# A change to a kernel

A Trainium2 kernel in raw Bass for eight cores. Each change is traced through the code before it is run; then its result is given, and at the end why.

## The inputs

From the reference program:

~~~python
kernel_name = 'mk_adaln_d1_jaxref_1024_45a2c3'
~~~

The reference program's inputs, by name, type and shape, before any split over the cores:

~~~text
L0_attn_X: float32 [8, 2048, 1024]
L0_attn_Wq: float32 [1024, 1024]
L0_attn_Wk: float32 [1024, 1024]
L0_attn_Wv: float32 [1024, 1024]
L0_attn_W_G: float32 [1024, 1024]
L0_attn_W_O: float32 [1024, 1024]
L0_ffn_W1: float32 [1024, 4096]
L0_ffn_b1: float32 [4096]
L0_ffn_quantum_phases: float32 [4096]
L0_ffn_quantum_weights_real: float32 [4096]
L0_ffn_quantum_weights_imag: float32 [4096]
L0_ffn_W2: float32 [4096, 1024]
L0_ffn_b2: float32 [1024]
L0_c: float32 [8, 1024]
L0_wmod: float32 [1024, 6144]
~~~

## The kernel

This version passes the check below. Parts that the changes do not touch are left out, as marked.

~~~python
import numpy as np
import ml_dtypes
from contextlib import ExitStack
import concourse.bass as bass
import concourse.mybir as mybir
from concourse.bass_utils import run_bass_kernel_spmd
F32 = mybir.dt.float32
BF16 = mybir.dt.bfloat16
AF = mybir.ActivationFunctionType
ALU = mybir.AluOpType
AX = mybir.AxisListType
S, D, H, DH = 2048, 1024, 8, 128
# ... lines 13 to 19 left out
GAMMA_C = [float(g ** 128) for g in GAMMAS]
# ... lines 21 to 32 left out
STREAM = [("ca", dk) for dk in range(8)] + [("sa", dk) for dk in range(8)]
# ... lines 34 to 37 left out
ITEM = {key: i for i, key in enumerate(STREAM)}
MODSEG = {"sa": 0, "ca": 1, "ga": 2, "sb": 3, "cb": 4, "gb": 5}
COLUMN = {key: i for i, key in enumerate([(nm, k) for nm in ("ga", "sb", "cb", "gb") for k in range(8)])}
def stream_table():
    slot, nth, behind = [], [], {}
    count, last = [0] * 8, [None] * 8
# ... lines 44 to 50 left out
        last[s] = i
    return slot, nth, behind
def row_slot_table():
    place = {}
    for k in range(8):
        place[("ga", k)] = k
        place[("wo", k)] = k if k < 4 else k + 4
    for nm in ("sb", "cb"):
        for k in range(8):
            place[(nm, k)] = (0, 1, 8, 9)[k % 4]
    for k in range(8):
        place[("gb", k)] = (2, 3, 0, 1)[k % 4]
    table, count = {}, [0] * 12
    for key, slot in place.items():
# ... lines 65 to 70 stand in the diff
    return (first if j < 8 else second), (j % 8) // 4, j % 4
HT_STEP = [[], [], [], [], [], [], [0, 1, 2], [3, 4, 5, 6, 7]]
MOD_STEP = [[], [], [0], [1], [2, 3], [4], [5, 6], [7]]
def bank_table():
    order = [("hT", 0, dk) for dk in range(8)] + [("vg", 0, j) for j in range(16)]
    first = len(order)
    for t in range(NT):
        for j in range(16 if t > 0 else 0):
            order.append(("vg", t, j))
        for s in range(8):
            n = 8 * t + s
            order.append(("q", n))
# ... lines 83 to 87 left out
    for fk in range(32):
# ... lines 89 to 100 left out
    table, count = {}, [0] * 8
# ... lines 102 to 106 left out
def build_program():
# ... lines 108 to 113 left out
    Wo_h = nc.dram_tensor("L0_attn_W_O", [D, D], F32, kind="ExternalInput").ap()
# ... lines 115 to 117 left out
    b2_h = nc.dram_tensor("L0_ffn_b2", [1, D], F32, kind="ExternalInput").ap()
    c_h = nc.dram_tensor("c_row", [1, D], F32, kind="ExternalInput").ap()
    wmT_h = nc.dram_tensor("wmod_T", [6 * D, D], F32, kind="ExternalInput").ap()
# ... lines 121 to 124 left out
    x2_h = nc.dram_tensor("x2_scratch", [S, D], F32).ap()
    out_h = nc.dram_tensor("OUT", [S, D], F32, kind="ExternalOutput").ap()
    BASE = 16512
    def at(name, off, shape, dtype=F32):
        return nc.alloc_sbuf_tensor_at(name, shape, dtype, offset=BASE + off)
# ... lines 130 to 134 left out
    wo = at("wo", 65536, [128, 8, 1024], BF16)
    v_sb = at("v_sb", 81920, [128, 4, 1024], BF16)
    g_sb = at("g_sb", 90112, [128, 4, 1024], BF16)
    gT = [at(f"gT{i}", 98304 + 8192 * i, [128, 8, 512], BF16) for i in range(2)]
# ... lines 139 to 143 left out
    A = 131072
# ... lines 145 to 154 left out
    gated = [at(f"gated{i}", A + 27648 + 1024 * i, [128, 4, 128], BF16) for i in range(3)]
# ... lines 156 to 159 left out
    hpre = at("hpre", 172032, [128, 4, 1024], BF16)
    slots = [at("slot0", 180224, [128, 1024]), at("slot1", 184320, [128, 1024]),
             at("slot2", 122880, [128, 1024]), at("slot3", 126976, [128, 1024])]
    slots += [at(f"slot{4 + i}", A + 8192 + 4096 * i, [128, 1024]) for i in range(4)]
# ... lines 164 to 166 left out
    rows += [at(f"row{8 + i}", 172032 + 4096 * i, [128, 1024]) for i in range(2)]
    rows += [at(f"row{10 + i}", 163840 + 4096 * i, [128, 1024]) for i in range(2)]
# ... lines 169 to 175 stand in the diff
    ga = at("ga", 198656, [128, 1024])
    u_b = [at(f"u{i}", 202752 + 1024 * i, [128, 512], BF16) for i in range(2)]
    t_b = [at(f"t{i}", 204800 + 2048 * i, [128, 512]) for i in range(2)]
    C = 208896
    id_bf = at("id_bf_sb", C, [128, 128], BF16)
    ones = at("ones_sb", C + 256, [128, 128])
    vecs = at("vecs_sb", C + 768, [128, 128])
    cols = at("cols_sb", C + 2592, [128, 17])
    sa_c = at("sa_c", C + 1376, [128, 8])
    ca_c = at("ca_c", C + 1408, [128, 8])
    sb_c = at("sb_c", C + 1440, [128, 8])
    cb_c = at("cb_c", C + 1472, [128, 8])
# ... lines 188 to 191 left out
    keep = at("keep_sb", C + 2688, [128, 128])
    mvA = at("mvA", C + 1984, [128, 4, 2])
    stdA = at("stdA", C + 2016, [128, 4])
    rstdA = at("rstdA", C + 2048, [128, 4])
    st6w = at("st6w", C + 2080, [128, 2, 6])
    mv2 = at("mv2", C + 2144, [128, 16, 2])
    std2 = at("std2", C + 2272, [128, 16])
    rstd2 = at("rstd2", C + 2336, [128, 16])
    ss = at("ss", C + 2400, [128, 2, 4])
    gstd = at("gstd", C + 2432, [128, 2, 4])
    grs = at("grs", C + 2464, [128, 2, 4])
# ... lines 203 to 215 stand in the diff
            return ctx.enter_context(nc.semaphore(name))
        psum = [ctx.enter_context(nc.psum_tensor(f"pb{i}", [128, 512], F32)) for i in range(8)]
# ... lines 218 to 222 left out
        s_b2 = sem("s_b2_loaded")
# ... lines 224 to 226 left out
        s_x0 = [sem(f"s_x0_{c}_loaded") for c in range(4)]
# ... lines 228 to 231 left out
        s_ld = [sem(f"s_slot{i}_loaded") for i in range(8)]
        s_cons = sem("s_stream_item_used")
# ... lines 234 to 236 left out
        s_wvf = [sem(f"s_wvf{k}_loaded") for k in range(8)]
# ... lines 238 to 241 left out
        s_lr = [sem(f"s_row{i}_loaded") for i in range(12)]
# ... lines 243 to 248 left out
        s_v = sem("s_dve_chain")
# ... lines 250 to 258 left out
        s_wg = [sem(f"s_wg{k}_loaded") for k in range(8)]
        s_wqk = [sem(f"s_wqk_head{h}_loaded") for h in range(8)]
        s_w1 = [sem(f"s_w1q{q}_loaded") for q in range(4)]
        s_w2 = [sem(f"s_w2q{q}_loaded") for q in range(4)]
# ... lines 263 to 267 left out
        s_m3 = sem("s_m123_ready")
        s_m4 = sem("s_m4_ready")
        s_mb = sem("s_mb_cast")
        s_mp = sem("s_mp_cast")
        s_av = sem("s_av_mm")
# ... lines 273 to 286 stand in the diff
            b, u = banks[key]
            eng.wait_ge(s_full[b], u + 1)
        def wait_copied(eng, key):
            b, u = banks[key]
            eng.wait_ge(s_free[b], u + 1)
        def bank(key):
            return psum[banks[key][0]]
        def sem_full(key):
            return s_full[banks[key][0]]
        def sem_copied(key):
            return s_free[banks[key][0]]
# ... lines 298 to 303 stand in the diff
                    dst = slots[slot_of[i]]
                    if kind in MODSEG:
                        src = wmT_h[MODSEG[kind] * 1024 + k * 128:MODSEG[kind] * 1024 + (k + 1) * 128, :]
                    elif kind == "x":
# ... lines 308 to 314 stand in the diff
                    sync.dma_start(dst[:, :], src).then_inc(s_ld[slot_of[i]], 16)
                def res_load(n):
# ... lines 317 to 327 stand in the diff
                    if n < 32:
                        wait_copied(sync, ("wo", e // 8, e % 8))
                        dst = x2_h[rows, cs]
# ... lines 331 to 339 stand in the diff
                        last = ("x", 4 * tt + c) if tt < 4 else ("x2", 4 * (tt - 4) + c)
                        sync.wait_ge(s_cons, ITEM[last] + 1)
# ... lines 342 to 347 stand in the diff
                    sync.dma_start_transpose(
                        gT[(n // 8) % 2][:, n % 8, :].rearrange("p (c d) -> p c d", c=4),
                        gated[n % 3][:, :, :].rearrange("p c d -> p (c d)")).then_inc(s_gtr[n % 3], 16)
# ... lines 351 to 368 left out
                for n in range(3):
                    res_load(n)
# ... lines 371 to 373 left out
                    issue(("x", 8 + c))
                for n in range(2, 8):
# ... lines 376 to 381 stand in the diff
                        gated_transposed(6 + g)
                    res_store(g)
# ... lines 384 to 409 left out
                for t in range(NT):
# ... lines 411 to 413 left out
                    for m in range(8):
                        if t < 3 and m == 0:
# ... lines 416 to 423 stand in the diff
                    for dst, src in ((wq, Wq_h), (wk, Wk_h)):
                        gpsimd.dma_start(dst[:, h, :, :], src[h * 128:(h + 1) * 128, :]
                                         ).then_inc(s_wqk[h], 16)
                def centre_right(k):
                    gpsimd.wait_ge(s_vm, k + 1)
                    gpsimd.tensor_tensor(wv[:, k, 512:1024].rearrange("p (h d) -> p h d", h=4),
                                         wvf[k][:, 512:1024].rearrange("p (h d) -> p h d", h=4),
                                         vmean[:, k, 4:8].unsqueeze(2).to_broadcast([128, 4, 128]),
                                         ALU.add).then_inc(s_wvp, 1)
                def row_load(nm, k):
                    slot, _ = row_of[(nm, k)]
                    if nm in MODSEG:
                        src = wmT_h[MODSEG[nm] * 1024 + k * 128:MODSEG[nm] * 1024 + (k + 1) * 128, :]
                    else:
                        src = Wo_h[k * 128:(k + 1) * 128, :]
                    gpsimd.dma_start(rows[slot][:, :], src).then_inc(s_lr[slot], 16)
# ... lines 440 to 477 left out
                for k in range(2):
                    gpsimd.wait_ge(s_wod, WO_ORDER.index(k) + 1)
# ... lines 480 to 494 left out
                wait_full(gpsimd, ("wo", 1, 7))
# ... lines 496 to 502 left out
                    row_load("gb", k)
# ... lines 504 to 510 stand in the diff
                    w1_block(2, h)
                for h in range(8):
                    wait_full(gpsimd, ("w1", 0, h) if h > 0 else ("k", 31))
                    w1_block(3, h)
                gpsimd.wait_ge(s_gated, 32)
# ... lines 516 to 521 stand in the diff
                    w2_block(1, f)
                wait_full(gpsimd, ("wo", 3, 7))
# ... lines 524 to 529 left out
            def _(tensor):
                pos = [0]
# ... lines 532 to 538 left out
                def transposes_h(tt, dk):
                    p = take(("hT", tt, dk))
                    if dk == 0:
                        tensor.wait_ge(s_cons, ITEM[("x", 4 * tt + 3)] + 1)
                    for c in range(4):
                        mm = tensor.matmul(p[:, c * 128:(c + 1) * 128], hpre[:, c, dk * 128:(dk + 1) * 128],
                                           id_bf[:, :], start=True, stop=True)
                    mm.then_inc(sem_full(("hT", tt, dk)), 1)
                def first_transposes():
                    p = [take(("hT", 0, dk)) for dk in range(8)]
                    for c in range(4):
                        tensor.wait_ge(s_x0n, c + 1)
                        for dk in range(8):
# ... lines 552 to 554 left out
                            if c == 3:
                                mm.then_inc(sem_full(("hT", 0, dk)), 1)
                def first_g():
# ... lines 558 to 572 left out
                    for j in range(8):
# ... lines 574 to 577 left out
                        mm.then_inc(sem_full(("vg", 0, j)), 1)
                def first_v():
                    p = {}
                    for dk in range(8):
# ... lines 582 to 587 left out
                        for j in range(8, 16):
# ... lines 589 to 594 left out
                            if dk == 7:
                                mm.then_inc(sem_full(("vg", 0, j)), 1)
# ... lines 597 to 604 left out
                def vg(t, j):
# ... lines 606 to 617 left out
                    mm.then_inc(sem_full(("vg", t, j)), 1)
                def proj(name, wt, n):
# ... lines 620 to 623 left out
                    for dk in range(8):
                        mm = tensor.matmul(p[:, :], wt[:, h, dk, :], hT_of(t)[:, dk, :],
                                           start=(dk == 0), stop=(dk == 7))
                    mm.then_inc(sem_full((name, n)), 1)
                def skt(n):
# ... lines 629 to 638 left out
                    for c in range(4):
                        mm = tensor.matmul(psum[3][:, c * 128:(c + 1) * 128], k[:, c, :], q[:, c, :],
                                           start=True, stop=True)
                    mm.then_inc(s_sc, 1)
                    if n > 0:
                        tensor.wait_ge(s_ktm, n)
                    for c in range(4):
# ... lines 646 to 653 stand in the diff
                            wait_copied(tensor, ("vg", 0, j))
                    if n > 0:
                        if n <= 24:
                            tensor.wait_ge(s_m4, n)
                        else:
                            tensor.wait_ge(s_m3, n)
                    for c in range(4 if n < 24 else 3):
                        mm = tensor.matmul(psum[5][:, c * 128:(c + 1) * 128], ktm[n % 2][:, c, :],
                                           v_sb[:, c, h * 128:(h + 1) * 128], start=True, stop=True)
                    mm.then_inc(s_kv, 1)
                def av(n):
# ... lines 665 to 670 left out
                    if n >= 2:
                        tensor.wait_ge(s_gated, n - 1)
                    for c in range(4):
                        out = p[:, c * 128:(c + 1) * 128]
                        cross = t > 0 or c > 0
                        mm = tensor.matmul(out, abuf[n % 2][:, c, :], v_sb[:, c, h * 128:(h + 1) * 128],
                                           start=True, stop=not cross)
                        if cross:
                            st = mp[:, h, :] if c == 0 else mb[:, c - 1, :]
                            mm = tensor.matmul(out, qring[n % 3][:, c, :], st, start=False, stop=True)
                    mm.then_inc(s_av, 1)
                def out_proj(t, g):
# ... lines 683 to 690 stand in the diff
                        mm = tensor.matmul(p[:, :], gT[t % 2][:, h, c * 128:(c + 1) * 128],
                                           wo[:, h, half * 512:(half + 1) * 512],
                                           start=(h == 0), stop=(h == 7))
                    mm.then_inc(sem_full(("wo", t, g)), 1)
                def tail(t, j):
# ... lines 696 to 706 stand in the diff
                        mm = tensor.matmul(p[:, :], act[:, fk, c * 128:(c + 1) * 128],
                                           w2[fk // 8][:, fk % 8, half * 512:(half + 1) * 512],
                                           start=(first and fk == fks[0]), stop=(last and fk == fks[-1]))
                    return mm
                tensor.wait_ge(s_crow, 16)
                tensor.wait_ge(s_ones, 1)
                for half in range(2):
                    tensor.matmul(psum[6 + half][:, :], ones[0:1, :], c_row[:, half * 512:(half + 1) * 512],
# ... lines 715 to 720 left out
                for t in range(NT):
# ... lines 722 to 726 left out
                    for s in range(8):
                        n = 8 * t + s
                        proj("q", wq, n)
                        if s >= 2 and t > 0:
# ... lines 731 to 736 stand in the diff
                        if s >= 1:
                            kv(n - 1)
# ... lines 739 to 742 left out
                for t in range(NT):
                    for fk in range(32):
# ... lines 745 to 752 left out
                        for dk in range(8):
                            if fk == 0:
                                tensor.wait_ge(s_h2, 8 * (t + 2) + dk + 1)
                            mm = tensor.matmul(p[:, :], w1[q][:, dk, f * 128:(f + 1) * 128], hT0[:, dk, :],
                                               start=(dk == 0), stop=(dk == 7))
                        mm.then_inc(sem_full(("w1", t, fk)), 1)
                        if t == 0 and 10 <= fk < 18:
                            out_proj(3, fk - 10)
                            if fk == 17:
# ... lines 762 to 767 stand in the diff
                        down = []
                        for q in (0, 1):
# ... lines 770 to 775 left out
                        for m in range(8):
                            for q in (2, 3):
# ... lines 778 to 780 left out
                                mm = w2_part(down[m], m, range(8 * q, 8 * q + 8), False, q == 3)
                            mm.then_inc(sem_full(("w2", 0, m)), 1)
                    else:
                        for m in range(8):
                            p = take(("w2", t, m))
                            for q in range(4):
                                if m == 0:
# ... lines 788 to 794 stand in the diff
                    key = ("hT", tt, dk)
                    wait_full(scalar, key)
                    scalar.activation(hT_of(tt)[:, dk, :], bank(key)[:, :], AF.Identity,
                                      bias=sa_c[:, dk:dk + 1], scale=ca_c[:, dk:dk + 1]
                                      ).then_inc(sem_copied(key), 1)
                def modulate(tt, dk):
# ... lines 801 to 806 left out
                    scalar.activation(hT_of(tt)[:, dk, :], hT_of(tt)[:, dk, :], AF.Identity,
                                      bias=bi[:, dk:dk + 1], scale=sc[:, dk:dk + 1]).then_inc(s_h2, 1)
# ... lines 809 to 813 left out
                def first_modulate(dk):
                    scalar.wait_ge(s_cons, ITEM[("sa", dk)] + 1)
                    scalar.wait_ge(s_hc, dk + 1)
                    scalar.activation(hT0[:, dk, :], hT0[:, dk, :], AF.Identity,
                                      bias=sa_c[:, dk:dk + 1], scale=ca_c[:, dk:dk + 1]).then_inc(s_h0, 1)
# ... lines 819 to 829 left out
                def vg_copy(t, j):
                    w, half, c = vg_kind(t, j)
                    key = ("vg", t, j)
                    if t > 0 and j == 8:
                        scalar.wait_ge(s_gated, 8 * t)
                    wait_full(scalar, key)
                    dst = v_sb if w == "v" else g_sb
                    scalar.activation(dst[:, c, half * 512:(half + 1) * 512], bank(key)[:, :],
                                      AF.Copy if w == "v" else AF.Silu).then_inc(sem_copied(key), 1)
                def k_copy(n):
                    key = ("k", n)
# ... lines 841 to 846 stand in the diff
                                      scale=cols[:, n % 8:n % 8 + 1]).then_inc(s_ktm, 1)
                def squares(n):
                    p = psum[6 + n % 2]
# ... lines 850 to 855 left out
                    scalar.activation(gstd[:, n % 2, :], ss[:, n % 2, :], AF.Sqrt,
                                      bias=cols[:, 9 + n % 8:10 + n % 8], scale=1.0 / 128.0
                                      ).then_inc(s_gstd, 1)
                def m4_cast(n):
                    h = n % 8
                    scalar.wait_ge(s_m4, n + 1)
                    scalar.activation(mp[:, h, :], mst[:, h, :], AF.Copy, scale=GAMMA_C[h]
                                      ).then_inc(s_mp, 1)
                def m_cast(n):
                    scalar.wait_ge(s_m3, n + 1)
                    scalar.activation(mb[:, :, :], chain[n % 2][:, :, :], AF.Copy,
                                      scale=GAMMA_C[n % 8]).then_inc(s_mb, 1)
                def ln_std(b):
                    scalar.wait_ge(s_lnv, b)
                    scalar.activation(stdA[:, :], mvA[:, :, 1], AF.Sqrt, bias=cols[:, 8:9]
                                      ).then_inc(s_lns, 1)
                def ln2_std(t):
                    scalar.wait_ge(s_l2v, 4 * (t + 1))
                    scalar.activation(std2[:, 4 * t:4 * t + 4], mv2[:, 4 * t:4 * t + 4, 1], AF.Sqrt,
                                      bias=cols[:, 8:9]).then_inc(s_l2s, 1)
                def tail_before(t, j):
# ... lines 877 to 882 stand in the diff
                        squares(n0 + 6)
                        if t < 3:
                            m4_cast(n0 + 6)
                    elif j == 3:
                        squares(n0 + 7)
                        if t < 3:
                            m4_cast(n0 + 7)
# ... lines 890 to 895 stand in the diff
                scalar.dma_start(vecs[:, :], vec_h).then_inc(s_vecs, 16)
                scalar.dma_start(keep[:, :], cst_h["keep"]).then_inc(s_keep, 16)
                for half in range(2):
                    scalar.wait_ge(s_crm, half + 1)
                    scalar.activation(silu_r[:, half * 512:(half + 1) * 512], psum[6 + half][:, :], AF.Silu
                                      ).then_inc(s_silu, 1)
                scalar.wait_ge(s_cols, 16)
                for c in range(4):
                    scalar.wait_ge(s_x0v, c + 1)
                    scalar.activation(stdA[:, c:c + 1], mvA[:, c, 1:2], AF.Sqrt, bias=cols[:, 8:9]
# ... lines 906 to 922 left out
                for t in range(NT):
# ... lines 924 to 935 left out
                    for s in range(8):
# ... lines 937 to 942 stand in the diff
                            squares(n - 2)
                            if t < 3:
                                m4_cast(n - 2)
                        if t > 0:
# ... lines 947 to 952 stand in the diff
                            for dk in HT_STEP[s]:
# ... lines 954 to 958 left out
                for t in range(NT):
                    for fk in range(32):
# ... lines 961 to 968 left out
                        scalar.activation(u_b[n % 2][:, :], bank(key)[:, :], AF.Sin,
                                          bias=be_c[:, fk:fk + 1], scale=0.1).then_inc(s_sin, 1)
# ... lines 971 to 978 left out
            def _(vector):
# ... lines 980 to 984 left out
                def loaded(key):
                    i = ITEM[key]
                    vector.wait_ge(s_ld[slot_of[i]], 16 * (nth_of[i] + 1))
# ... lines 988 to 1018 left out
                def ln_stats(srcs, part=range(4)):
                    for c in part:
                        x = srcs(c)
                        vector.bn_stats(st6[:, c, 0, :], x[:, 0:512])
                        op = vector.bn_stats(st6[:, c, 1, :], x[:, 512:1024])
                    if 3 not in part:
                        return
                    after(op)
                    for c in range(4):
                        op = vector.bn_aggr(mvA[:, c, :], st6[:, c, :, :])
                    op.then_inc(s_lnv, 1)
                def ln_normalise(b, srcs, used, part=range(4)):
                    if 0 in part:
                        vector.wait_ge(s_lns, b)
                        after(vector.reciprocal(rstdA[:, :], stdA[:, :]))
                        if b <= 2:
                            wait_full(vector, ("hT", b - 1, 7))
                    for c in part:
                        if b == 3:
                            vector.wait_ge(s_tr[c], 16)
                        vector.tensor_scalar(hpre[:, c, :], srcs(c)[:, :], mvA[:, c, 0:1], rstdA[:, c:c + 1],
                                             ALU.subtract, ALU.mult).then_inc(used, 1)
# ... lines 1041 to 1043 left out
                def ln2_normalise(t, c):
# ... lines 1045 to 1047 left out
                    vector.tensor_scalar(hpre[:, c, :], x[:, :], mv2[:, i, 0:1], rstd2[:, i:i + 1],
                                         ALU.subtract, ALU.mult).then_inc(s_cons, 1)
# ... lines 1050 to 1055 left out
                def first_normalise(c):
                    vector.wait_ge(s_x0s, c + 1)
                    after(vector.reciprocal(rstdA[:, c:c + 1], stdA[:, c:c + 1]))
                    vector.tensor_scalar(hpre[:, c, :], x0[c][:, :], mvA[:, c, 0:1], rstdA[:, c:c + 1],
                                         ALU.subtract, ALU.mult).then_inc(s_x0n, 1)
                def first_column(name, dk, dst):
                    x = loaded((name, dk))
                    vector.scalar_tensor_tensor(x[:, :], x[:, :], 1.0, silu_r[:, :], ALU.mult, ALU.mult,
                                                accum_out=dst[:, dk:dk + 1]).then_inc(s_cons, 1)
                    vector.wait_ge(s_cons, ITEM[(name, dk)] + 1)
# ... lines 1066 to 1077 left out
                def mod_column(nm, k, dst):
                    x = row_loaded(nm, k)
                    vector.scalar_tensor_tensor(x[:, :], x[:, :], 1.0, silu_r[:, :], ALU.mult, ALU.mult,
                                                accum_out=dst[:, k:k + 1]).then_inc(s_col, 1)
                def clamp_column(nm, col, dg):
# ... lines 1083 to 1087 left out
                    vector.tensor_mul(dg[:, :, :], id_bf[:, :].unsqueeze(1).to_broadcast([128, 8, 128]),
                                      col[:, :].unsqueeze(2).to_broadcast([128, 8, 128])).then_inc(s_diag, 1)
                def wo_scale(k):
                    x = row_loaded("wo", k)
                    vector.tensor_mul(wo[:, k, :], x[:, :], ga[:, :]).then_inc(s_wod, 1)
                def wv_means(k):
# ... lines 1094 to 1097 left out
                    vector.tensor_scalar(mean, mean, -1.0 / 128.0, None, ALU.mult).then_inc(s_vm, 1)
# ... lines 1099 to 1110 left out
                def second_modulate(dk):
                    key = ("hT", 1, dk)
                    wait_full(vector, key)
                    vector.tensor_scalar(hT1[:, dk, :], bank(key)[:, :], ca_c[:, dk:dk + 1], sa_c[:, dk:dk + 1],
                                         ALU.mult, ALU.add).then_inc(sem_copied(key), 1)
# ... lines 1116 to 1128 left out
                def states(n):
# ... lines 1130 to 1136 left out
                    for c in range(4 if t < 3 else 3):
                        dst = ch[:, c, :] if c < 3 else mst[:, h, :]
# ... lines 1139 to 1141 left out
                        else:
                            src = mst[:, h, :] if c == 0 else ch[:, c - 1, :]
                            op = vector.scalar_tensor_tensor(dst, src, GAMMA_C[h], kv, ALU.mult, ALU.add)
                        if c < 2:
                            after(op)
                        elif c == 2:
                            op.then_inc(s_m3, 1)
                            if t < 3:
                                vector.wait_ge(s_m3, n + 1)
                        else:
                            op.then_inc(s_m4, 1)
                def gate(n):
# ... lines 1154 to 1161 stand in the diff
                                                         grs[:, n % 2, c:c + 1],
                                                         g_sb[:, c, h * 128:(h + 1) * 128],
                                                         ALU.mult, ALU.mult)
# ... lines 1165 to 1173 stand in the diff
                    if g % 2 == 1:
                        after(op)
                        vector.bn_aggr(mv2[:, 4 * t + g // 2, :], st6w[:, :, :]).then_inc(s_l2v, 1)
                def tail(t, j):
                    n0 = 8 * t
                    if j == 0:
                        mask(n0 + 7)
                        if t >= 1:
                            ln2_reciprocal(t - 1)
                    elif j == 1:
                        states(n0 + 7)
# ... lines 1185 to 1187 left out
                def from_stream(t):
                    return lambda c: loaded(("x", 4 * t + c))
                def in_slots(t):
                    return lambda c: slots[slot_of[ITEM[("x", 4 * t + c)]]]
# ... lines 1192 to 1215 left out
                for t in range(NT):
                    for j in range(16 if t > 0 else 0):
# ... lines 1218 to 1232 left out
                        if t == 2:
                            if j == 6:
# ... lines 1235 to 1237 left out
                                ln_normalise(3, in_slots(3), s_cons)
                        if t == 3 and j == 6:
# ... lines 1240 to 1245 left out
                                ln2_normalise(0, c)
                            for k in range(6):
# ... lines 1248 to 1253 stand in the diff
                            states(n - 1)
                        if s >= 2:
# ... lines 1256 to 1269 stand in the diff
                            mod_column("cb", s // 2, cb_c)
                        if t == 3 and s in (1, 3):
                            mod_column("gb", 6 + s // 2, gb_c)
                for t in range(NT):
                    if t == 2:
                        ln2_reciprocal(3)
                    for fk in range(32):
# ... lines 1277 to 1279 left out
                        tb = t_b[n % 2]
# ... lines 1281 to 1283 left out
                        vector.scalar_tensor_tensor(tb[:, :], u_b[n % 2][:, :], ap_c[:, fk:fk + 1],
                                                    bank(key)[:, :], ALU.mult, ALU.add
                                                    ).then_inc(sem_copied(key), 1)
                        wait_copied(vector, key)
                        vector.tensor_scalar(act[:, fk, :], tb[:, :], b1_c[:, fk:fk + 1], 0.0,
                                             ALU.add, ALU.max).then_inc(s_act, 1)
                        if t == 0 and 10 <= fk < 18:
                            residual(3, fk - 10)
                        if t == 0 and fk == 4:
# ... lines 1293 to 1299 stand in the diff
                        if 1 <= t < 3 and fk in (20, 22, 24, 26):
                            ln2_normalise(t + 1, (fk - 20) // 2)
# ... lines 1302 to 1311 stand in the diff
                        wait_copied(vector, key)
                        vector.tensor_add(xr[:, :], xr[:, :], tb[:, :]).then_inc(s_outr, 1)
# ... lines 1314 to 1348 left out
~~~

## The check

Each version is built for the chip and then run in the instruction-level simulator with its race detector on. The run must end, and the outputs must be finite and agree with the reference within bounds. A version can fail by a data race, a semaphore race, a deadlock, NaN or inf, wrong values, a read of memory that it has not written, or a refusal by the build. The simulator fills memory that was never written with NaN and refuses most reads of bytes that still belong to an earlier tile. The race detector takes semaphore waits and drains, with what follows from them, as order. Queue order serves between TensorE's matmuls and transposes, except in the row-tile case below; on another engine it does not order a compute instruction's write after an earlier compute instruction's read, whatever the distance. It also counts as data races, when nothing orders them, two engines on one PSUM bank and 32-partition quadrant, reads included; two matmuls from different row tiles of one tiling mode into one bank and quadrant; and two Pool instructions in which different Q7 cores both read or both write the same 16 partitions, the cores being counted from each operand's start partition. A wait on an engine's compute instruction covers its earlier compute instructions. Most reads of SBUF or PSUM bytes last written under another tensor's name are refused, padding included.

## Change 1, to the kernel above

~~~diff
--- before.py
+++ after.py
@@ -65,6 +65,11 @@
         table[key] = (slot, count[slot])
         count[slot] += 1
     return table
+def xres_table():
+    place = [n % 5 if n < 32 else (n - 32) % 3 for n in range(64)]
+    return place, [place[:n].count(place[n]) for n in range(64)]
+GT_BY_PE = [n for n in range(32) if n // 8 in (0, 3)]
+GT_BY_DMA = [n for n in range(32) if n not in GT_BY_PE]
 WO_ORDER = (4, 5, 0, 1, 2, 3, 6, 7)
 def vg_kind(t, j):
     first, second = ("g", "v") if t == 0 else ("v", "g")
@@ -169,7 +174,7 @@
     wvf = [at(f"wvf{k}", 65536 + 4096 * k if k < 4 else 98304 + 4096 * (k - 4), [128, 1024])
            for k in range(8)]
     diag = [at("diag0", 77824, [128, 8, 128]), at("diag1", 194560, [128, 8, 128])]
-    xres = [at(f"xres{i}", 188416 + 2048 * i, [128, 512]) for i in range(3)]
+    xres = [at(f"xres{i}", 188416 + 2048 * i if i < 3 else 192512 + 2048 * i, [128, 512]) for i in range(5)]
     quant = at("quant", 188416, [128, 6, 96])
     gb = at("gb", 194560, [128, 1024])
     gbb2 = at("gbb2", 198656, [128, 1024])
@@ -203,13 +208,15 @@
     vmean = at("vmean", A + 31744, [128, 8, 8])
     gb_c = at("gb_c", C + 2496, [128, 8])
     sgn_c = at("sgn_c", C + 2528, [128, 8])
-    dummy = at("dummy", C + 2560, [128, 2])
+    dummy = at("dummy", C + 2560, [128, 8])
+    nmrA = dummy[:, 4:8]
     b1_c = vecs[:, 0:32]
     hbuf = [hT0, hT1]
     def hT_of(tt):
         return hbuf[tt % 2] if tt < 4 else hT0
     slot_of, nth_of, behind = stream_table()
     row_of = row_slot_table()
+    xr_of, xr_nth = xres_table()
     banks, order = bank_table()
     with ExitStack() as ctx:
         def sem(name):
@@ -273,14 +280,17 @@
         s_gsq = sem("s_gn_squares")
         s_gstd = sem("s_gn_std")
         s_gated = sem("s_gated_ready")
-        s_xl = [sem(f"s_xres{i}_loaded") for i in range(3)]
-        s_st = [sem(f"s_xres{i}_stored") for i in range(3)]
+        s_xl = [sem(f"s_xres{i}_loaded") for i in range(5)]
+        s_st = [sem(f"s_xres{i}_stored") for i in range(5)]
+        s_nmr = sem("s_ln_offset_ready")
         s_l2v = sem("s_ln2_var_ready")
         s_l2s = sem("s_ln2_std_ready")
         s_sin = sem("s_sin_ready")
         s_act = sem("s_act_ready")
         s_outr = sem("s_out_ready")
         s_tr = [sem(f"s_hpre{c}_transposed") for c in range(4)]
+        s_gtp = sem("s_gated_transposed_mm")
+        s_gtc = sem("s_gated_transposed_copied")
         s_gtr = [sem(f"s_gated{i}_transposed") for i in range(3)]
         s_h2 = sem("s_h_modulated_in_place")
         def wait_full(eng, key):
@@ -298,6 +308,8 @@
         with nc.Block("blk") as blk:
             @blk.sync
             def _(sync):
+                def stored(n):
+                    sync.wait_ge(s_st[xr_of[n]], 16 * (xr_nth[n] + 1))
                 def issue(key):
                     kind, k = key
                     i = ITEM[key]
@@ -308,7 +320,7 @@
                         src = X_h[k * 128:(k + 1) * 128, :]
                     else:
                         for e in (2 * k, 2 * k + 1):
-                            sync.wait_ge(s_st[e % 3], 16 * (e // 3 + 1))
+                            stored(e)
                         src = x2_h[k * 128:(k + 1) * 128, :]
                     if i in behind:
                         sync.wait_ge(s_cons, behind[i] + 1)
@@ -317,11 +329,11 @@
                     e = n % 32
                     rows, cs = slice((e // 2) * 128, (e // 2 + 1) * 128), slice((e % 2) * 512, (e % 2 + 1) * 512)
                     if n >= 32:
-                        sync.wait_ge(s_st[e % 3], 16 * (e // 3 + 1))
+                        stored(e)
                         src = x2_h[rows, cs]
                     else:
                         src = X_h[rows, cs]
-                    sync.dma_start(xres[n % 3][:, :], src).then_inc(s_xl[n % 3], 16)
+                    sync.dma_start(xres[xr_of[n]][:, :], src).then_inc(s_xl[xr_of[n]], 16)
                 def res_store(n):
                     e = n % 32
                     rows, cs = slice((e // 2) * 128, (e // 2 + 1) * 128), slice((e % 2) * 512, (e % 2 + 1) * 512)
@@ -331,9 +343,17 @@
                     else:
                         sync.wait_ge(s_outr, e + 1)
                         dst = out_h[rows, cs]
-                    sync.dma_start(dst, xres[n % 3][:, :]).then_inc(s_st[n % 3], 16)
-                    if 3 <= n + 2 < 64:
-                        sync.wait_ge(s_st[(n - 1) % 3], 16 * ((n - 1) // 3 + 1))
+                    sync.dma_start(dst, xres[xr_of[n]][:, :]).then_inc(s_st[xr_of[n]], 16)
+                    if 5 <= n + 3 < 32:
+                        stored(n - 2)
+                        res_load(n + 3)
+                    elif n == 31:
+                        for m in (30, 31, 27):
+                            stored(m)
+                        for m in range(32, 35):
+                            res_load(m)
+                    elif 35 <= n + 2 < 64:
+                        stored(n - 1)
                         res_load(n + 2)
                 def transposed(tt):
                     for c in range(4):
@@ -342,6 +362,8 @@
                         sync.dma_start_transpose(hT_of(tt)[:, :, c * 128:(c + 1) * 128], hpre[:, c, :]
                                                  ).then_inc(s_tr[c], 16)
                 def gated_transposed(n):
+                    if n not in GT_BY_DMA:
+                        return
                     sync.wait_ge(s_gated, n + 1)
                     if n % 8 == 0 and n >= 16:
                         wait_full(sync, ("wo", n // 8 - 2, 7))
@@ -376,6 +398,8 @@
                     gated_transposed(n)
                 wait_full(sync, ("k", 7))
                 sync.wait_ge(s_wod, 8)
+                for n in (3, 4):
+                    res_load(n)
                 transposed(2)
                 for g in range(8):
                     if g >= 2:
@@ -416,8 +440,8 @@
                             wait_full(sync, ("w1", t, 31))
                             transposed(5 + t)
                         res_store(32 + 8 * t + m)
-                for i in range(3):
-                    sync.wait_ge(s_st[i], 16 * len(range(i, 64, 3)))
+                for n in range(61, 64):
+                    stored(n)
             @blk.gpsimd
             def _(gpsimd):
                 def head_weights(h):
@@ -504,7 +528,6 @@
                 for dk in range(8):
                     wait_full(gpsimd, ("vg", 3, 7 + dk))
                     w1_block(0, dk)
-                gpsimd.dma_start(gbb2[:, :], b2_h.to_broadcast([128, D])).then_inc(s_b2, 16)
                 for h in range(8):
                     wait_full(gpsimd, ("q", 24 + h))
                     w1_block(1, h)
@@ -516,6 +539,10 @@
                 for f in range(8):
                     wait_full(gpsimd, ("w1", 0, f + 8))
                     w2_block(0, f)
+                for n in (28, 29):
+                    gpsimd.wait_ge(s_st[xr_of[n]], 16 * (xr_nth[n] + 1))
+                wait_copied(gpsimd, ("wo", 3, 6))
+                gpsimd.dma_start(gbb2[:, :], b2_h.to_broadcast([128, D])).then_inc(s_b2, 16)
                 gpsimd.wait_ge(s_cons, ITEM[("x2", 7)] + 1)
                 for f in range(8):
                     wait_full(gpsimd, ("w1", 0, f + 16))
@@ -646,8 +673,25 @@
                         mm = tensor.matmul(psum[4][:, c * 128:(c + 1) * 128], k[:, c, :], id_bf[:, :],
                                            start=True, stop=True)
                     mm.then_inc(s_ktp, 1)
+                moved = [0]
+                def gt(n):
+                    tensor.wait_ge(s_gated, n + 1)
+                    if moved[0] > 0:
+                        tensor.wait_ge(s_gtc, moved[0])
+                    moved[0] += 1
+                    last = min(n + 1, 8 * (n // 8) + 7)
+                    if n < 24:
+                        tensor.wait_ge(s_m4, last + 1)
+                    else:
+                        tensor.wait_ge(s_m3, last + 1)
+                    for c in range(4):
+                        mm = tensor.matmul(psum[5][:, c * 128:(c + 1) * 128], gated[n % 3][:, c, :], id_bf[:, :],
+                                           start=True, stop=True)
+                    mm.then_inc(s_gtp, 1)
                 def kv(n):
                     h = n % 8
+                    if moved[0] > 0:
+                        tensor.wait_ge(s_gtc, moved[0])
                     tensor.wait_ge(s_ktm, n + 1)
                     if n == 0:
                         for j in range(8, 16):
@@ -683,8 +727,12 @@
                     c, half = g // 2, g % 2
                     p = take(("wo", t, g))
                     if g == 0:
-                        for i in range(3):
-                            tensor.wait_ge(s_gtr[i], 16 * len(range(i, 8 * t + 8, 3)))
+                        if 8 * t in GT_BY_PE:
+                            tensor.wait_ge(s_gtc, GT_BY_PE.index(8 * t + 7) + 1)
+                        else:
+                            for i in range(3):
+                                tensor.wait_ge(s_gtr[i], 16 * len([n for n in GT_BY_DMA
+                                                                   if n % 3 == i and n < 8 * t + 8]))
                         if t == 0:
                             tensor.wait_ge(s_wod, 8)
                     for h in range(8):
@@ -696,11 +744,17 @@
                     n0 = 8 * t
                     if j == 0:
                         skt(n0 + 7)
+                        if n0 in GT_BY_PE:
+                            gt(n0 + 5)
                     elif j == 1:
                         av(n0 + 6)
                         kv(n0 + 7)
                     elif j == 3:
                         av(n0 + 7)
+                        if n0 in GT_BY_PE:
+                            gt(n0 + 6)
+                    elif j == 6 and n0 in GT_BY_PE:
+                        gt(n0 + 7)
                 def w2_part(p, m, fks, first, last):
                     c, half = m // 2, m % 2
                     for fk in fks:
@@ -731,6 +785,8 @@
                             av(n - 2)
                         if s >= 1:
                             skt(n - 1)
+                        if s >= 3 and n in GT_BY_PE:
+                            gt(n - 3)
                         proj("k", wk, n)
                         if s >= 2 and t == 0:
                             av(n - 2)
@@ -762,6 +818,7 @@
                                 tensor.wait_ge(s_mask, 32)
                                 tensor.wait_ge(s_ktm, 32)
                                 tensor.wait_ge(s_m3, 32)
+                                tensor.wait_ge(s_gtc, len(GT_BY_PE))
                                 tensor.wait_ge(s_gated, 32)
                                 tensor.wait_ge(s_rowc, 4)
                     if t == 0:
@@ -788,7 +845,7 @@
                                     tensor.wait_ge(s_act, 32 * t + 8 * q + 8)
                                 mm = w2_part(p, m, range(8 * q, 8 * q + 8), q == 0, q == 3)
                             mm.then_inc(sem_full(("w2", t, m)), 1)
-                assert pos[0] == len(order)
+                assert pos[0] == len(order) and moved[0] == len(GT_BY_PE)
             @blk.scalar
             def _(scalar):
                 def hT_copy(tt, dk):
@@ -841,6 +898,9 @@
                     wait_full(scalar, key)
                     scalar.activation(kring[n % 2][:, :, :], bank(key)[:, :], AF.Copy
                                       ).then_inc(sem_copied(key), 1)
+                def gt_copy(n):
+                    scalar.wait_ge(s_gtp, GT_BY_PE.index(n) + 1)
+                    scalar.activation(gT[(n // 8) % 2][:, n % 8, :], psum[5][:, :], AF.Copy).then_inc(s_gtc, 1)
                 def ktm_copy(n):
                     scalar.wait_ge(s_ktp, n + 1)
                     scalar.activation(ktm[n % 2][:, :, :], psum[4][:, :], AF.Copy,
@@ -877,6 +937,8 @@
                     n0 = 8 * t
                     if j == 0:
                         ktm_copy(n0 + 7)
+                        if n0 in GT_BY_PE:
+                            gt_copy(n0 + 5)
                         if t >= 1:
                             ln2_std(t - 1)
                     elif j == 1:
@@ -890,6 +952,8 @@
                 def tail_behind(t, j):
                     if j == 1:
                         m_cast(8 * t + 7)
+                    if j in (3, 6) and 8 * t in GT_BY_PE:
+                        gt_copy(8 * t + 5 + j // 3)
                 scalar.dma_start(c_row[:, :], c_h).then_inc(s_crow, 16)
                 scalar.dma_start(cols[:, :], cst_h["cols"]).then_inc(s_cols, 16)
                 scalar.dma_start(id_bf[:, :], cst_h["id_bf"]).then_inc(s_id, 16)
@@ -937,6 +1001,8 @@
                         n = 8 * t + s
                         if s >= 1:
                             ktm_copy(n - 1)
+                        if s >= 3 and n in GT_BY_PE:
+                            gt_copy(n - 3)
                         if t == 0:
                             k_copy(n)
                         if s >= 2:
@@ -947,6 +1013,13 @@
                             k_copy(n)
                         if t == 0 and s == 4:
                             ln_std(1)
+                        if t == 0 and s == 5:
+                            scalar.wait_ge(s_nmr, 1)
+                            scalar.wait_ge(s_cons, ITEM[("x", 5)] + 1)
+                            for c in (2, 3):
+                                scalar.activation(hpre[:, c, :], slots[slot_of[ITEM[("x", 4 + c)]]][:, :],
+                                                  AF.Identity, bias=nmrA[:, c:c + 1], scale=rstdA[:, c:c + 1]
+                                                  ).then_inc(s_cons, 1)
                         if s >= 1:
                             m_cast(n - 1)
                         if t == 0:
@@ -1154,8 +1227,11 @@
                     h = n % 8
                     vector.wait_ge(s_gstd, n + 1)
                     after(vector.reciprocal(grs[:, n % 2, :], gstd[:, n % 2, :]))
-                    if n >= 3:
-                        vector.wait_ge(s_gtr[n % 3], 16 * (n // 3))
+                    if n >= 3 and n - 3 in GT_BY_PE:
+                        vector.wait_ge(s_gtp, GT_BY_PE.index(n - 3) + 1)
+                    elif n >= 3:
+                        vector.wait_ge(s_gtr[n % 3], 16 * len([m for m in GT_BY_DMA
+                                                               if m % 3 == n % 3 and m < n]))
                     for c in range(4):
                         op = vector.scalar_tensor_tensor(gated[n % 3][:, c, :],
                                                          psum[6 + n % 2][:, c * 128:(c + 1) * 128],
@@ -1165,9 +1241,9 @@
                     op.then_inc(s_gated, 1)
                 def residual(t, g):
                     key, n = ("wo", t, g), 8 * t + g
-                    xr = xres[n % 3]
+                    xr = xres[xr_of[n]]
                     wait_full(vector, key)
-                    vector.wait_ge(s_xl[n % 3], 16 * (n // 3 + 1))
+                    vector.wait_ge(s_xl[xr_of[n]], 16 * (xr_nth[n] + 1))
                     vector.tensor_add(xr[:, :], bank(key)[:, :], xr[:, :]).then_inc(sem_copied(key), 1)
                     wait_copied(vector, key)
                     op = vector.bn_stats(st6w[:, g % 2, :], xr[:, :])
@@ -1248,6 +1324,12 @@
                                 mod_column("gb", k, gb_c)
                     for s in range(8):
                         n = 8 * t + s
+                        if t == 0 and 1 <= s <= 4:
+                            ln_stats(from_stream(1), [s - 1])
+                        if t == 0 and s == 5:
+                            ln_normalise(1, in_slots(1), s_cons, [0, 1])
+                            vector.scalar_tensor_tensor(nmrA, mvA[:, :, 0], -1.0, rstdA[:, :],
+                                                        ALU.mult, ALU.mult).then_inc(s_nmr, 1)
                         q_copy(n)
                         if s >= 1:
                             mask(n - 1)
@@ -1256,14 +1338,10 @@
                             gate(n - 2)
                         if t > 0:
                             residual(t - 1, s)
-                        if t == 0 and 1 <= s <= 3:
-                            ln_stats(from_stream(1), ([0], [1], [2, 3])[s - 1])
                         if t == 0:
                             for dk in HT_STEP[s]:
                                 if dk % 2 == 1:
                                     second_modulate(dk)
-                        if t == 0 and 4 <= s <= 5:
-                            ln_normalise(1, in_slots(1), s_cons, ([0, 1], [2, 3])[s - 4])
                         if t == 1 and s % 2 == 1:
                             mod_column("sb", s // 2, sb_c)
                         if t == 2 and s % 2 == 1:
@@ -1293,7 +1371,7 @@
                             clamp_column("gb", gb_c, diag[1])
                         if t == 0 and 5 <= fk < 9:
                             ln2_normalise(1, fk - 5)
-                        if t == 0 and fk == 20:
+                        if t == 0 and fk == 27:
                             vector.wait_ge(s_b2, 16)
                             vector.wait_ge(s_rowc, 4)
                             vector.tensor_mul(gbb2[:, :], gbb2[:, :], gb[:, :]).then_inc(s_gbb2, 1)
@@ -1302,10 +1380,10 @@
                     for m in range(8):
                         key, e = ("w2", t, m), 8 * t + m
                         n, cs = 32 + e, slice((m % 2) * 512, (m % 2 + 1) * 512)
-                        tb, xr = t_b[m % 2], xres[n % 3]
+                        tb, xr = t_b[m % 2], xres[xr_of[n]]
                         if e == 0:
                             vector.wait_ge(s_gbb2, 1)
-                        vector.wait_ge(s_xl[n % 3], 16 * (n // 3 + 1))
+                        vector.wait_ge(s_xl[xr_of[n]], 16 * (xr_nth[n] + 1))
                         after(vector.tensor_add(xr[:, :], xr[:, :], gbb2[:, cs]))
                         wait_full(vector, key)
                         vector.tensor_mul(tb[:, :], bank(key)[:, :], gb[:, cs]).then_inc(sem_copied(key), 1)
~~~

### Trace

1. Inventory, in diff order.
 - `xres_table`, `GT_BY_PE` (n 0-7 and 24-31) and `GT_BY_DMA` (8-23).
 - `xres` grows to five; slots 3 and 4 lie at 198656 and 200704, over `ga` and `gbb2`.
 - `dummy` widens to 8 columns and `nmrA` is its columns 4:8.
 - New semaphores `s_nmr`, `s_gtp`, `s_gtc`; five `s_xl` and five `s_st`.
 - Sync: `stored`, new load distances in `res_store`, early return in `gated_transposed`, loads 3 and 4 after `s_wod`.
 - GpSimd: the `gbb2` load moves later.
 - TensorE: `gt` into `psum[5]`, called in `tail` and the head loop; waits in `kv`, `out_proj` and at fk 17.
 - ScalarE: `gt_copy`, and two normalise activations at t 0, s 5.
 - VectorE: `gate` and `residual` waits, layernorm moved, fk 20 becomes fk 27.

2. Bytes. `dummy` runs from C+2560 to C+2592, where `cols` starts, so it fits. Slots 3 and 4 cover 198656 to 202752, up to `u_b`. Hidden uses of `dummy` are not shown, so a shape clash there cannot be judged.

3. Are `ga` bytes still read when loads 3 and 4 land? `wo_scale` reads `ga` and increments `s_wod`. Sync runs `sync.wait_ge(s_wod, 8)` just before `res_load(3)`. Closed by that line among the printed readers.

4. `gt` in bank 5. At t 0, s 3 (n 3) TensorE issues `gt(0)`; the last `kv` issued is `kv(1)`. `last` = 1, so it waits `s_m4` >= 2, set by the final bank-5 read of `states(1)`. `kv(2)` then waits `s_gtc` >= 1. In the tail, `gt(5)` at j 0 has last 6, with `kv(6)` issued before it; `gt(6)` at j 3 has last 7, after `kv(7)`. For n >= 24 only three chunks exist and `s_m3` marks the third. The bank's later users are held by `tensor.wait_ge(s_gtc, len(GT_BY_PE))` at fk 17. Every writer and reader of bank 5 is chained.

5. Can `gt` deadlock? At slot s it needs `gate(n-3)` and `states(n-2)`, both in the vector's slot s-1. These need `av(n-3)` and `kv(n-2)`, issued by TensorE in slot s-1, and scalar copies of that slot. No cycle. The tail for t 3 is called from hidden lines; `assert ... moved[0] == len(GT_BY_PE)` guards the TensorE side only.

6. `gate` and `out_proj` counts. n 8 waits `s_gtp` >= 6 (n 5), n 11 waits `s_gtr[2]` >= 16 (m 8), n 26 waits 96 (8, 11, 14, 17, 20, 23), n 27 waits `s_gtp` >= 9 (n 24). `out_proj(0,0)` waits `s_gtc` >= 8, `out_proj(3,0)` 16. All counts match. `gT[1]` is rewritten at n 24 only after `gt(24)`, which follows `out_proj(1, *)` on TensorE, and TensorE matmuls complete in program order.

7. Split layernorm. Vector s 4 finishes `ln_stats` with `s_lnv`; scalar s 4 runs `ln_std(1)`; vector s 5 waits `s_lns` >= 1, computes `rstdA` under `after`, normalises chunks 0 and 1, and writes `nmrA` = -mean * rstd. Scalar waits `s_nmr` and `s_cons` for x 5 before adding its two increments, so the two engines' increments are ordered. The vector's next `s_cons` increments follow `s_lns` >= 2, raised by scalar afterwards. `Identity` with per-partition scale and bias gives the same value. That piece is sound.

8. `xres` reuse, steady state. `res_store(2)` waits `stored(0)` and loads 5 into slot 0. Besides the store, `residual(0,0)` reads the slot in `bn_stats(st6w..., xr)`, issued after the increment of `s_free`. Is that read ordered before the load? `res_store(2)` first waits `("wo",0,2)` copied, an increment of the `tensor_add` of residual 2, later on VectorE than `bn_stats` of residuals 0 and 1. A wait on a compute instruction covers the engine's earlier compute instructions. Trip n 28 loads 31 into slot 1 after `stored(26)`, with copied 28 covering the stats of 26. Ordered.

9. The `gbb2` load. It waits stores 28 and 29 and `wait_copied(gpsimd, ("wo", 3, 6))`. That increment comes from residual 30, after the stats of 28 and 29. Here the `bn_stats` read is explicitly covered. The waits resolve at fk 16, and the vector first needs `s_b2` at fk 27.

10. The switch at n 31. `res_store(31)` waits `("wo",3,7)` copied, issues the store from slot 31 % 5 = 1, then waits stored 30, 31, 27 and loads 32, 33, 34 into slots 0, 1, 2.
 - Load 32, slot 0: last user 30; its stats precede the `tensor_add` of 31. Covered.
 - Load 34, slot 2: last user 27. Covered.
 - Load 33, slot 1: last user 31 itself. VectorE does `tensor_add(...).then_inc(sem_copied(key), 1)`, `wait_copied(vector, key)`, then `bn_stats(..., xr[:, :])`, which reads `xres[1]`.

 What orders that `bn_stats` before the DMA write of load 33? Sync waited only for the `tensor_add` increment. `stored(31)` reports the store DMA, which itself waited for the same increment. `res_load(33)` adds `stored(1)`, long past. None follows `bn_stats` of 31.

11. Does another sync wait cover it? It would need an increment raised by that `bn_stats` or by something ordered after it, so not before fk 17 of t 0 on VectorE. The printed sync waits before `res_store(31)` concern earlier work; the x2 normalise of rows 4-7 is at fk 5 to 8. The wait on `("w1", t, 31)` sits in the later t loop beside `res_store(32 + ...)`. Lines 384-409 are partly left out, so an unseen wait is possible, but the printed lines show none. In the old code load n+2 took the slot of n-1, always one residual back, so the `copied` wait for n covered its stats.

12. Remaining places. `res_store(33)` loads 35 into slot 0 after `stored(32)`; the reads of 32 end with the `s_outr` increment. The last waits on 61 to 63 cover every slot in use.

13. Weighing. PSUM bank 5, the `gated` ring, the layernorm split and the `gbb2` move all close. Load 33 writes `xres[1]` while `bn_stats` of residual 31 may still read it, with no semaphore between them. In time the read would very likely be over, so values would stand, but the detector goes by order. The forecast is a data race in SBUF between a sync DMA write and a VectorE read.

Verdict before the run: it fails with a data race (chance of passing: 13 in 100).

### Result

The version failed with a data race.

~~~text
RaceCondition: Single-core race (core 0)
WRITE(xres1_121) without proper synchronization with prior op READ(xres1_121) which is DVE instruction #669, but this WRITE is only synchronized with DVE instructions through #668. The current op is SDMA packets on HWDGE queue of SP (qSPDynamicHW) engines 0,1,2,3,4,5,6,7,8,9,10,11,12,13,14,15 (#141 on engine 0).
Prior Instruction I-8558 : DVE BNStats out=[dt.float32@st6w_149_set+6:[[12, 128], [1, 6]]] in=[dt.float32@xres1_121_set:[[512, 128], [1, 512]]]  update:S[s_dve_chain]++1
Current Instruction I-454 :  SP DMACopy out=[dt.float32@xres1_121_set:[[512, 128], [1, 512]]] in=[dt.float32@x2_scratch_set+512:[[1024, 128], [1, 512]]] queue=qSPDynamicHW mode=Copy oob_is_err=True cce_op=AluOpType.bypass single_packet=False ant_dge_precooked=True  update:S[s_xres1_loaded]+=16
~~~

## Trying a fix

Step 10 found it: DVE #669 is the `bn_stats` of `residual(3, 7)` reading `xres[1]`, the current write is load 33, and the order reached, #668, is the `tensor_add`. The repair is a sync wait on `s_l2v` at 16, which the `bn_aggr` behind that read raises.

~~~diff
--- before.py
+++ after.py
@@ -349,4 +349,5 @@
                         res_load(n + 3)
                     elif n == 31:
+                        sync.wait_ge(s_l2v, 16)
                         for m in (30, 31, 27):
                             stored(m)
~~~

Each `residual` with odd `g` adds one to `s_l2v`, four per row tile, so 16 arrives only with `residual(3, 7)`, behind its `bn_stats`. That residual needs none of loads 32 to 34, so no cycle arises, and no printed line raises the count further. The other slot reuses already have a later `tensor_add` or `s_outr` behind their last read. The main risk is a fault in the final loop that this race hid. Chance of passing: 88 in 100.

The patched version passed the check.

The pass confirms that the wait on `s_l2v` at 16 orders the last statistics read before load 33, and no second fault appeared; the patched version was not run on a chip. The patch cures the fault. Loads 32 and 34 now wait for that `bn_aggr` too, although their slots needed no more order. The printed code shows no other place to mend.

## Why change 1 failed

The deciding rule, from the check, is that a wait on a compute instruction covers that engine's earlier compute instructions, not later ones. In the passing kernel load n + 2 took the slot of n - 1, so the copied wait for n came after the statistics of n - 1: load 33 went to slot 0, last used by 30.

On a chip nothing orders the pair either. The Trainium skill's page "DMA: Bandwidth & Descriptors" puts about 2 µs of fixed cost on the store, so the read likely finishes first; not run.

The trace in hindsight. The forecast was right, by the real cause, and step 10 decided it. Recounted and holding: load 32 meets 30 and load 34 meets 27 in their slots; n 11 waits 16, n 26 waits 96, n 27 waits 9. In step 11 the words `partly left out` are wrong, since lines 384-409 are left out whole.

Step 11 left an unseen wait possible in those lines; the message settles that none covers the read. Step 5 rested partly on hidden tail calls for t 3, and step 2 on hidden uses of `dummy`; the pass of the patched version shows that neither trips the check.

To carry over. When a buffer ring changes length or switches its mapping part-way, find for each reload the slot's last user and its last reader, and check that the reload waits for that reader or for something ordered after it, not only for the write and the store.
